# A change to a kernel

A Trainium2 kernel in Tile. Each change is traced through the code before it is run; then its result is given, and at the end why.

## The inputs

From the reference program:

~~~python
kernel_name = 'mk_adj_resnorm_d2_adj_256_572df4'
def setup_inputs(seed: int = 0):
    np.random.seed(seed)
    _w = jnp.asarray
    def _rec_inputs():
        import jax
        import jax.numpy as jnp
        _gk = jax.random.key(seed)
        x = -0.0002928 + 1 * jax.random.normal(jax.random.fold_in(_gk, 1), (16, 1024, 256), jnp.float32)
        _a = jax.random.bernoulli(jax.random.fold_in(_gk, 2), 0.015625, (1024, 1024))
        _a = jnp.logical_or(_a, jnp.swapaxes(_a, -1, -2))
        _a = jnp.logical_or(_a, jnp.eye(1024, dtype=bool))
        _af = _a.astype(jnp.float32)
        _af = _af * jax.random.uniform(jax.random.fold_in(_gk, 3), (1024, 1024), jnp.float32, 0.05, 5.06092)
        adj = _af
        return x, adj
    x, adj = _rec_inputs()
    def _L0_gnn_setup():
        import jax, jax.numpy as jnp
        import numpy as np
        HEADS = 4
        key = jax.random.key(seed)
        k1, k2, k3 = jax.random.split(key, 3)
        B, N, C = (16, 1024, 256)
        x = jax.random.normal(k1, (B, N, C), dtype=jnp.float32)
        para = jnp.ones((1, C, 32, 32), dtype=jnp.float32)
        adj = jax.random.normal(k2, (N, N), dtype=jnp.float32)
        kv_w = jax.random.normal(k3, (C, 2 * C), dtype=jnp.float32) * 0.02
        return {'x': x, 'para': para, 'adj': adj, 'kv_w': kv_w}
    _L0_gnn_all = _L0_gnn_setup()
    _L0_gnn_in = {k: v for k, v in _L0_gnn_all.items() if k in ('para', 'kv_w', )}
    del _L0_gnn_all
    def _L1_gnn_setup():
        import jax, jax.numpy as jnp
        import numpy as np
        N = 6890
        B = 32
        IN_DIM = 256
        HID_DIM = 128
        def _make_adj(key):
            a = jax.random.uniform(key, (N, N), dtype=jnp.float32)
            a = (a < 0.001).astype(jnp.float32)
            a = jnp.maximum(a, a.T)
            deg = jnp.sum(a, axis=1, keepdims=True)
            return a / jnp.maximum(deg, 1.0)
        def _graph_conv(x, adj, w_loop, w_neigh, b):
            loop = jnp.einsum('bnd,dh->bnh', x, w_loop)
            neigh = jnp.einsum('nm,bmh->bnh', adj, jnp.einsum('bnd,dh->bnh', x, w_neigh))
            return loop + neigh + b
        key = jax.random.key(seed)
        k = jax.random.split(key, 8)
        s1 = 1.0 / np.sqrt(IN_DIM)
        s2 = 1.0 / np.sqrt(HID_DIM)
        return {'x': jax.random.normal(k[0], (B, N, IN_DIM), dtype=jnp.float32), 'adj': _make_adj(k[1]), 'w1_loop': jax.random.normal(k[2], (IN_DIM, HID_DIM), dtype=jnp.float32) * s1, 'w1_neigh': jax.random.normal(k[3], (IN_DIM, HID_DIM), dtype=jnp.float32) * s1, 'b1': jnp.zeros((HID_DIM,), dtype=jnp.float32), 'w2_loop': jax.random.normal(k[4], (HID_DIM, IN_DIM), dtype=jnp.float32) * s2, 'w2_neigh': jax.random.normal(k[5], (HID_DIM, IN_DIM), dtype=jnp.float32) * s2, 'b2': jnp.zeros((IN_DIM,), dtype=jnp.float32)}
    _L1_gnn_all = _L1_gnn_setup()
    _L1_gnn_in = {k: v for k, v in _L1_gnn_all.items() if k in ('w1_loop', 'w1_neigh', 'b1', 'w2_loop', 'w2_neigh', 'b2', )}
    del _L1_gnn_all
    return {
        "x": x,
        "adj": adj,
        "L0_gnn_para": _L0_gnn_in["para"],
        "L0_gnn_kv_w": _L0_gnn_in["kv_w"],
        "L1_gnn_w1_loop": _L1_gnn_in["w1_loop"],
        "L1_gnn_w1_neigh": _L1_gnn_in["w1_neigh"],
        "L1_gnn_b1": _L1_gnn_in["b1"],
        "L1_gnn_w2_loop": _L1_gnn_in["w2_loop"],
        "L1_gnn_w2_neigh": _L1_gnn_in["w2_neigh"],
        "L1_gnn_b2": _L1_gnn_in["b2"],
    }
~~~

## The kernel

This version passes the check below. Parts that the changes do not touch are left out, as marked.

~~~python
import math
from contextlib import ExitStack
import concourse.bass as bass
import concourse.tile as tile
from concourse import mybir
from concourse.bass import ts
from concourse.masks import make_identity
from concourse._compat import with_exitstack
F32 = mybir.dt.float32
I32 = mybir.dt.int32
AF = mybir.ActivationFunctionType
ALU = mybir.AluOpType
# ... lines 13 to 28 left out
):
    nc = tc.nc
    B, N, C = x.shape
    P = 128
    NT = N // P
    NC = C // P
    HEADS = 4
    HD = C // HEADS
    HID = w1_loop.shape[1]
    FB = 512
    NJ = N // FB
    TJ = FB // P
    EPS = 1e-5
    EPS2 = EPS / 2.25
# ... lines 43 to 46 left out
    S = 32
    NB = N // S
    LIFT = 32.0
    UNITS = [(pair, j) for pair in range(NC) for j in range(NJ)]
    Q = P // S
    const = ctx.enter_context(tc.tile_pool(name="const", bufs=1))
    xpool = ctx.enter_context(tc.tile_pool(name="xpool", bufs=3))
    work = ctx.enter_context(tc.tile_pool(name="work", bufs=1))
    small = ctx.enter_context(tc.tile_pool(name="small", bufs=4))
    psum = ctx.enter_context(tc.tile_pool(name="psum", bufs=2, space=bass.MemoryType.PSUM))
    dram = ctx.enter_context(tc.tile_pool(name="dram", bufs=2, space=bass.MemoryType.DRAM))
    def big_psum(name):
        return psum.tile([P, N], F32, tag="big", name=name, bufs=3)
    def half_psum(name):
        return big_psum(name)[:, 0:FB]
    def bank_psum(name):
        return psum.tile([P, FB], F32, tag="bank", name=name, bufs=2)
    def load_x(b, name):
        xb = xpool.tile([P, NT, C], F32, tag="x", name=f"x_{name}")
        nc.sync.dma_start(out=xb, in_=x[b].rearrange("(t p) c -> p t c", p=P))
        return xb
    def row_tile(name):
        return work.tile([P, N], F32, tag="row", name=name, bufs=ROWS)
    def load_blocked(b, name):
        tiles = []
        for cc in range(NC):
            t = row_tile(f"xB_{name}_{cc}")
# ... lines 74 to 80 left out
    x_first = xpool.tile([P, NT, C], F32, tag="x", name="x_0")
    kvw_sb = const.tile([P, NC, 2 * C], F32, name="kvw_sb")
    for t0 in range(0, NT, 2):
        nc.sync.dma_start(out=x_first[:, t0:t0 + 2, :],
                          in_=x[0, t0 * P:(t0 + 2) * P, :].rearrange("(t p) c -> p t c", p=P))
    for eng, cols in (nc.scalar, slice(0, C)), (nc.sync, slice(C, 2 * C)):
        eng.dma_start(out=kvw_sb[:, :, cols], in_=kv_w[:, cols].rearrange("(cc p) f -> p cc f", p=P))
    w1l_sb = const.tile([P, NC, HID], F32, name="w1l_sb")
    w1n_sb = const.tile([P, NC, HID], F32, name="w1n_sb")
    w2l_sb = const.tile([HID, C], F32, name="w2l_sb")
    w2n_sb = const.tile([HID, C], F32, name="w2n_sb")
# ... lines 92 to 97 stand in the diff
            a11, a21, a12, a22 = (kvw_sb[:, cc, ts(2 * k + kb, P)] for cc in range(NC) for kb in range(NC))
            s1, s2, s3, s4 = (t[:, ts(4 * k + n, P)] for n in range(4))
            nc.gpsimd.tensor_add(s1, a21, a22)
            nc.gpsimd.tensor_sub(s2, s1, a11)
            nc.gpsimd.tensor_sub(s3, a11, a21)
            nc.gpsimd.tensor_sub(s4, a12, s2)
        nc.sync.dma_start(out=kv_sums, in_=t)
        return t
    def load_weights():
        nc.sync.dma_start(out=w1l_sb, in_=w1_loop.rearrange("(cc p) f -> p cc f", p=P))
        nc.sync.dma_start(out=w1n_sb, in_=w1_neigh.rearrange("(cc p) f -> p cc f", p=P))
        nc.sync.dma_start(out=w2l_sb, in_=w2_loop)
        nc.sync.dma_start(out=w2n_sb, in_=w2_neigh)
        nc.sync.dma_start(out=b1_sb, in_=b1.rearrange("(p o) -> p o", o=1))
        nc.sync.dma_start(out=b2_sb, in_=b2.rearrange("(o f) -> o f", o=1).to_broadcast([P, C]))
        for w in (w2l_sb, w2n_sb, b2_sb):
# ... lines 114 to 119 stand in the diff
    nc.gpsimd.memset(neg_half, -0.5)
    ones_sb = const.tile([P, 1], F32, name="ones_sb")
    nc.gpsimd.memset(ones_sb, 1.0)
    fold = const.tile([P, Q, S], F32, name="fold")
    nc.vector.tensor_reduce(fold[:, 0, :], ident.rearrange("p (i k) -> p k i", k=S), AX.X, ALU.add)
    for a in range(1, Q):
        nc.vector.tensor_copy(fold[:, a, :], fold[:, 0, :])
    c_sums = const.tile([P, S + NT], F32, name="c_sums")
# ... lines 128 to 133 left out
    far_adj = {n: dram.tile([2, P, N], F32, tag=f"adj_{n}", name=f"adjT_{n}", bufs=1)
               for n in (*QUARTERS.values(), 1, 2, 3, 4)}
    def fetch(n, name):
        rows = []
        for h in range(2):
            rows.append(row_tile(f"adj_{n}_{name}_{h}"))
            nc.sync.dma_start(out=rows[h], in_=far_adj[n][h])
        return rows
    def store(n, rows):
        for h in range(2):
            nc.sync.dma_start(out=far_adj[n][h], in_=rows[h])
    def of_rows(rows, k):
        return rows[k // 2][:, ts(k % 2, FB)]
# ... lines 147 to 150 left out
    def adj_sums(quarters, k):
        w11, w12, w21, w22 = (of_rows(quarters[ij], k) for ij in QUARTERS)
        t13, t24 = (row_tile(f"adjT_{n}_{k}") for n in (13, 24))
        t = {1: t13[:, 0:FB], 3: t13[:, FB:N], 2: t24[:, 0:FB], 4: t24[:, FB:N]}
# ... lines 155 to 160 left out
    def adj_blocked(mt):
        t = row_tile(f"adjB_{mt}")
# ... lines 163 to 167 left out
    def channel_major(blocked, name):
        dst = work.tile([P, NC, N], F32, tag="xT", name=name, bufs=2)
        for cc in range(NC):
            nc.vector.transpose(dst[:, cc, :], blocked[cc])
        return dst
    def prepare_first(xb):
        xT = work.tile([P, NC, N], F32, tag="xT", name="xT_0", bufs=2)
        pts = [[half_psum(f"xT_ps_0_{cc}") for cc in range(NC)], [bank_psum(f"xT_ps_1_{cc}") for cc in range(NC)]]
        for j in range(NJ):
# ... lines 177 to 179 left out
            for cc in range(NC):
                (nc.vector.tensor_copy if cc else nc.scalar.copy)(xT[:, cc, ts(j, FB)], pts[j][cc])
        return xT
    def first_sums(xb):
        c_col = small.tile([P, NT], F32, tag="c_col", name="c_col_0", bufs=1)
        for j in range(NJ):
            rows = slice(j * TJ, (j + 1) * TJ)
# ... lines 187 to 195 left out
    def fold_sums(part, name, psum_tile=bank_psum):
        pm = psum_tile(f"{name}_ps")
        nc.tensor.matmul(pm[:, 0:NB], fold.rearrange("p a k -> p (a k)"), part[:, 0, :], start=True, stop=True)
        return pm[:, 0:NB]
    def join(part):
        nc.vector.tensor_add(part[:, 0, :], part[:, 0, :], part[:, 1, :])
    class NodeSums:
# ... lines 203 to 209 left out
        def turn(self):
            self.turned = small.tile([P, S], F32, tag="mean", name=f"c_turned_{self.name}", bufs=2)
            nc.vector.transpose(self.turned, self.square)
        def line(self):
            self.nodes = dram.tile([1, N], F32, tag="line", name=f"line_{self.name}")
            dst = self.nodes.rearrange("o (t a r) -> a (o t) r", a=Q, r=S)
            for a in range(Q):
                nc.sync.dma_start(out=dst[a], in_=self.turned[a * S:a * S + NT, :])
        def row(self):
            self.q.c_row = work.tile([P, N], F32, tag="c_row", name=f"c_row_{self.name}")
            nc.sync.dma_start(out=self.q.c_row, in_=self.nodes.to_broadcast([P, N]))
        def all(self):
            self.turn()
            self.line()
            self.row()
    def statistics(mv, xb, ts_, name):
        for t in ts_:
            st = small.tile([P, nc.vector.BN_STATS_DIM], F32, tag="st", name=f"st_{name}_{t}")
            nc.vector.bn_stats(st, xb[:, t, :])
            nc.vector.bn_aggr(mv[:, t, :], st)
    def reciprocal_deviation(mv, name, eps, count=NT):
        rstd = small.tile([P, NT], F32, tag="rstd", name=f"rstd_{name}", bufs=2)[:, 0:count]
        nc.vector.tensor_scalar_add(rstd, mv[:, :, 1], eps)
        nc.gpsimd.tensor_tensor(rstd, rstd, neg_half[:, 0:count], ALU.pow)
        return rstd
    def normalize(mv, rstd, xb, count=NT):
        for t in range(count):
            nc.vector.tensor_scalar(xb[:, t, :], xb[:, t, :], mv[:, t, 0:1], rstd[:, t:t + 1],
                                    op0=ALU.subtract, op1=ALU.mult)
    def layernorm(xb, name):
        mv = small.tile([P, NT, 2], F32, tag="mv", name=f"mv_{name}", bufs=2)
        statistics(mv, xb, range(NT), name)
        normalize(mv, reciprocal_deviation(mv, name, EPS), xb)
    def by_node(t):
        return t.rearrange("p (bn r) -> p bn r", r=S)
    class BlockedNorm:
        def __init__(self, xB, sums, name):
            self.xB, self.sums, self.name = xB, sums, name
        def mean(self):
            mean = small.tile([P, NB], F32, tag="mean", name=f"mean1_{self.name}", bufs=2)
            nc.vector.tensor_scalar_mul(mean, fold_sums(self.sums, f"sum1_{self.name}"), 1.0 / C)
            for cc in range(NC):
                x_cc = by_node(self.xB[cc])
                nc.vector.tensor_sub(x_cc, x_cc, mean.unsqueeze(2).to_broadcast([P, NB, S]))
        def squares(self):
            self.sq = [row_tile(f"sq_{self.name}_{cc}") for cc in range(NC)]
            for cc in range(NC):
                nc.scalar.activation(self.sq[cc], self.xB[cc], AF.Square)
        def sum_squares(self):
            self.part = small.tile([P, NC, NB], F32, tag="part", name=f"sq_part_{self.name}", bufs=2)
            for cc in range(NC):
                nc.vector.tensor_reduce(self.part[:, cc, :], by_node(self.sq[cc]), AX.X, ALU.add)
            join(self.part)
        def variance(self):
            self.rstd = small.tile([P, NB], F32, tag="rstd1", name=f"rstd1_{self.name}", bufs=2)
            nc.vector.tensor_scalar(self.rstd, fold_sums(self.part, f"sum2_{self.name}", half_psum), 1.0 / C, EPS,
                                    op0=ALU.mult, op1=ALU.add)
            nc.gpsimd.tensor_tensor(self.rstd, self.rstd, neg_half, ALU.pow)
        def scale(self):
            for cc in range(NC):
                x_cc = by_node(self.xB[cc])
                nc.vector.tensor_mul(x_cc, x_cc, self.rstd.unsqueeze(2).to_broadcast([P, NB, S]))
        def spread(self):
            self.x1T = channel_major(self.xB, f"x1T_{self.name}")
            self.nodes = nodes = dram.tile([N, C], F32, tag="x1d", name=f"x1d_{self.name}", bufs=3)
            for cc in range(NC):
                for a in range(Q):
                    c0 = cc * P + a * S
                    nc.sync.dma_start(out=nodes[:, c0:c0 + S].rearrange("(bn k) r -> k bn r", k=S),
                                      in_=by_node(self.xB[cc][a * S:(a + 1) * S, :]))
    def keys(b, xT, between=lambda: None):
        kT = work.tile([P, NC, N], F32, tag="kT", name=f"kT_{b}")
        for kb in range(NC):
            pk = big_psum(f"k_ps_{b}_{kb}")
            for j in range(NJ):
                if kb == 1 and j == 1:
                    between()
# ... lines 287 to 289 left out
            nc.scalar.copy(kT[:, kb, :], pk)
        return kT
    def value_group(b, v, xT, g, copy):
        per = FB // C
        pv = bank_psum(f"v_ps_{b}_{g}")
        for i in range(per):
            for cc in range(NC):
                nc.tensor.matmul(pv[:, ts(i, C)], xT[:, cc, ts(g * per + i, P)], kvw_sb[:, cc, C:2 * C],
                                 start=(cc == 0), stop=(cc == NC - 1))
        copy(v[:, g * per:(g + 1) * per, :], pv.rearrange("p (i c) -> p i c", c=C))
    def values(b, xT, copy=nc.scalar.copy, groups=NT * C // FB):
        v = work.tile([P, NT, C], F32, tag="v", name=f"v_{b}")
        for g in range(groups):
            value_group(b, v, xT, g, copy)
        return v
    class KeysValues:
# ... lines 306 to 310 left out
        def first_sums(self):
            w11, w12, w21, w22 = (self.xT[:, cc, ts(j, FB)] for cc in range(NC) for j in range(NJ))
            t13, t24 = (row_tile(f"K_{self.b}_{k}") for k in range(2))
            t1, t3, t2, t4 = t13[:, 0:FB], t13[:, FB:N], t24[:, 0:FB], t24[:, FB:N]
            nc.vector.tensor_sub(t1, w12, w11)
            nc.vector.tensor_sub(t2, w22, t1)
            self.w = {1: w11, 2: w21, 3: w22, 4: t4, 5: t1, 6: t2, 7: t3}
# ... lines 318 to 322 left out
        def load(self, t=None):
            if t is None:
                t = row_tile(f"kv_sums_{self.b}")
                nc.sync.dma_start(out=t, in_=kv_sums)
            self.a = []
            for k in range(2):
                a11, a21, a12, a22 = (kvw_sb[:, cc, ts(2 * k + kb, P)] for cc in range(NC) for kb in range(NC))
                s1, s2, s3, s4 = (t[:, ts(4 * k + n, P)] for n in range(4))
                self.a.append({1: a11, 2: a12, 3: s4, 4: a22, 5: s1, 6: s2, 7: s3})
        def key(self, n, dst, again=False):
            nc.tensor.matmul(dst, self.a[0][n], self.w[n], start=not again, stop=True, skip_group_check=again)
        def value(self, n, dst, again=False):
# ... lines 335 to 337 left out
        def run(self, between=lambda: None, later=lambda: None):
            self.start()
            self.middle(between, later)
            return self.end()
        def start(self):
# ... lines 343 to 345 left out
            def copies(name):
                s12, s34 = (row_tile(f"{name}snap_{b}_{k}") for k in range(2))
                return s12[:, 0:FB], s12[:, FB:N], s34[:, 0:FB], s34[:, FB:N]
            self.ksnap, self.vsnap = copies("k"), copies("v")
            p1, y1 = self.ksnap[0], self.vsnap[0]
# ... lines 351 to 364 left out
        def middle(self, between, later, sixth=lambda: None, seventh=lambda: None, third=None,
                   copies=(nc.scalar.copy,) * 3):
            b, kT, block, tiles = self.b, self.kT, self.block, self.tiles
            add = nc.vector.tensor_add
            (_, u1, u3, p7), (_, z1, z3, y7) = self.ksnap, self.vsnap
            k_first, v_first = self.k_first, self.v_first
            copy = copies[0]
# ... lines 372 to 376 left out
            copy = copies[1]
# ... lines 378 to 388 left out
            copy = copies[2]
            later()
            def lower():
                add(kT[:, 1, FB:N], u3, p7)
                add(block(1, 1), tiles(z3), tiles(y7))
# ... lines 394 to 403 left out
        def end(self):
            add = nc.vector.tensor_add
# ... lines 406 to 410 left out
    class Queries:
# ... lines 412 to 427 left out
        def likeness(self, t):
            wg = row_tile(f"wg_{self.b}_{t}")
            nc.scalar.activation(wg, self.c_row, AF.Abs, bias=self.c_col[:, t:t + 1], scale=-1.0)
            nc.scalar.activation(wg, wg, AF.Tanh, scale=-0.5 / C)
            self.wg[t] = wg
# ... lines 433 to 449 left out
    class FastQueries(Queries):
# ... lines 451 to 455 left out
        def left(self, eng):
            s12, s34 = (row_tile(f"S_{self.b}_{k}").rearrange("p (s t c) -> p s t c", s=2, c=P) for k in range(2))
            eng.tensor_add(s12[:, 0], self.block(1, 0), self.block(1, 1))
            eng.tensor_sub(s12[:, 1], s12[:, 0], self.block(0, 0))
            eng.tensor_sub(s34[:, 0], self.block(0, 0), self.block(1, 0))
            eng.tensor_sub(s34[:, 1], self.block(0, 1), s12[:, 1])
            self.S = [s12[:, 0], s12[:, 1], s34[:, 0], s34[:, 1]]
        def right(self, k):
# ... lines 464 to 468 left out
            t4 = self.t4[:, ts(k % 2, FB)]
# ... lines 470 to 478 left out
        def step(self, k, halfway=None, at=7):
# ... lines 480 to 485 left out
            t12, t4 = self.T.pop(k)
# ... lines 487 to 495 left out
        def end(self, between, aside):
# ... lines 497 to 500 left out
            add = nc.vector.tensor_add
            p1 = row_tile(f"P1_{self.b}")[:, h0]
# ... lines 503 to 514 left out
        def scale(self):
# ... lines 516 to 518 left out
    class Attention:
# ... lines 520 to 524 left out
        def scores(self, u, first=None, summed=True):
            b, (pair, j) = self.b, UNITS[u]
            self.pr[u] = prs = []
            for mt in range(NT):
# ... lines 529 to 535 left out
                for s in range(2):
                    rows = slice(s * HD, (s + 1) * HD)
# ... lines 538 to 558 left out
        def partial(self, u):
# ... lines 560 to 562 left out
            if u % 2 == 0:
                self.part = small.tile([P, 2, N // S], F32, tag="den_part", name=f"den_part_{b}_{u}", bufs=2)
# ... lines 565 to 569 left out
        def outputs(self, u, psum_tile=bank_psum, turned=True):
# ... lines 571 to 586 left out
        def add(self, *units):
            b, half = self.b, FB // S
            u0, n = units[0], len(units)
            pd = bank_psum(f"den_ps_{b}_{u0}")
            den = pd[:, 0:2 * half * n]
            part = [self.parts.pop(u) for u in units][0]
            nc.tensor.matmul(den, fold.rearrange("p a k -> p (a k)"),
                             part[:, u0 % 2:u0 % 2 + n, :].rearrange("p u k -> p (u k)"), start=True, stop=True)
            den = den.rearrange("p (u s h) -> p u s h", u=n, s=2)
            rden = self.rden[:, u0 * half:(u0 + n) * half].rearrange("p (u h) -> p u h", u=n)
            for s in range(2):
                rows = slice(s * HD, (s + 1) * HD)
                nc.vector.reciprocal(rden[rows], den[rows, :, s, :])
            for k, u in enumerate(units):
                pair, j = UNITS[u]
                o = by_node(self.o.pop(u))
                nc.vector.tensor_mul(o, o, rden[:, k, :].unsqueeze(2).to_broadcast([P, half, S]))
                dst = by_node(self.xB[pair][:, ts(j, FB)])
                nc.vector.tensor_add(dst, dst, o)
                nc.vector.tensor_reduce(self.sums[:, pair, ts(j, half)], dst, AX.X, ALU.add)
            if u == len(UNITS) - 1:
                join(self.sums)
# ... lines 609 to 612 left out
    def safe_attention(b, xb, qT, kT, v):
        for pair in range(NC):
            for j in range(NJ):
                pav = bank_psum(f"zav_{b}_{pair}_{j}")
                den = small.tile([P, TJ, 2], F32, tag="den", name=f"zden_{b}_{pair}_{j}", bufs=2)
                for s in range(2):
                    rows = slice(s * HD, (s + 1) * HD)
# ... lines 620 to 635 left out
                        pT = work.tile([P, FB], F32, tag="row", name=f"zpT_{b}_{pair}_{j}_{s}_{mt}", bufs=ROWS)
# ... lines 637 to 653 left out
    def blocked_of(xb, name):
        tiles = []
        for cc in range(NC):
            t = row_tile(f"x1B_{name}_{cc}")
            dst = t.rearrange("p (t i r) -> p t i r", i=Q, r=S)
# ... lines 659 to 664 left out
    class GraphConv:
# ... lines 666 to 670 left out
        def inner(self):
            b, xT = self.b, self.xT
            p1 = big_psum(f"t1_ps_{b}")
# ... lines 674 to 679 left out
        def loop(self, ph, j, start=False, again=False):
            for cc in range(NC):
                nc.tensor.matmul(ph, w1l_sb[:, cc, :], self.xT[:, cc, ts(j, FB)],
                                 start=(start and cc == 0), stop=False, skip_group_check=again)
        def relu(self, j, src):
            if j == 0:
                self.h1T = row_tile(f"h1T_{self.b}")
            nc.scalar.activation(self.h1T[:, ts(j, FB)], src, AF.Relu, bias=b1_sb, scale=1.0 / LIFT)
        def first(self, quarters, between=None):
            for j in range(NJ):
                ph = half_psum(f"h1_ps_{self.b}_{j}")
                self.loop(ph, j, start=True)
                for mt in range(NT):
                    if (j, mt) == (0, TJ) and between:
                        between()
                    nc.tensor.matmul(ph, self.t1[:, mt, :], adj_block(mt // TJ, j, mt % TJ, quarters),
                                     start=False, stop=(mt == NT - 1))
                self.relu(j, ph)
        def turn_blocks(self):
            h1B = row_tile(f"h1B_{self.b}")
            nc.vector.transpose(h1B, self.h1T)
            self.h1d = dram.tile([N, HID], F32, tag="h1d", name=f"h1d_{self.b}", bufs=2)
# ... lines 702 to 704 left out
        def load_h1(self):
            self.h1 = row_tile(f"h1_{self.b}")
            nc.sync.dma_start(out=self.h1.rearrange("p (t f) -> p t f", f=HID),
                              in_=self.h1d.rearrange("(t p) f -> p t f", p=P))
        def turn(self, j):
            if j == 0:
                self.h1 = row_tile(f"h1_{self.b}")
            pt = half_psum(f"h1n_ps_{self.b}_{j}")
            for i in range(TJ):
                nc.tensor.transpose(pt[:, ts(i, P)], self.h1T[:, ts(j * TJ + i, P)], ident)
            nc.scalar.copy(self.h1[:, ts(j, FB)], pt)
# ... lines 716 to 719 left out
        def second(self, quarters, between=None):
            self.uT = row_tile(f"uT_{self.b}")
            self.pu = [bank_psum(f"u_ps_{self.b}_{j}") for j in range(NJ)]
            for j, pu in enumerate(self.pu):
                self.neighbours(j, pu, range(TJ), quarters)
                if j and between:
                    between()
                self.neighbours(j, pu, range(TJ, NT), quarters)
                nc.scalar.copy(self.uT[:, ts(j, FB)], pu)
        def outer(self, g, per, p2, onto=False):
            for i in range(per):
                t = g * per + i
                first = not onto and i % (FB // C) == 0
                nc.tensor.matmul(p2[:, ts(i, C)], self.uT[:, ts(t, P)], w2n_sb, start=first, stop=False,
                                 skip_group_check=not first)
                nc.tensor.matmul(p2[:, ts(i, C)], self.h1T[:, ts(t, P)], w2l_sb, start=False, stop=True,
                                 skip_group_check=not first)
        def residual(self, g, per, p2):
            z = row_tile(f"z_{self.b}_{g}")[:, 0:per * C].rearrange("p (i c) -> p i c", c=C)
            nc.vector.tensor_add(z, p2.rearrange("p (i c) -> p i c", c=C),
                                 b2_sb.unsqueeze(1).to_broadcast([P, per, C]))
            rows = self.x[:, g * per:(g + 1) * per, :]
            nc.vector.scalar_tensor_tensor(rows, z, 0.0, rows, op0=ALU.max, op1=ALU.add)
        def last(self):
            per = N // C
            filled = []
            for g in range(NT // per):
                p2 = big_psum(f"h2_ps_{self.b}_{g}")
                self.outer(g, per, p2)
# ... lines 749 to 757 stand in the diff
            nc.sync.dma_start(out=dst.rearrange("(t p) c -> p t c", p=P), in_=self.x)
        def finish_aside(self, dst):
            shift = small.tile([P, NT], F32, tag="shift", name=f"shift_{self.b}", bufs=1)
            nc.vector.scalar_tensor_tensor(shift, self.mv[:, :, 0], -1.0, self.rstd, op0=ALU.mult, op1=ALU.mult)
            for t in range(NT):
                nc.scalar.activation(self.x[:, t, :], self.x[:, t, :], AF.Identity, bias=shift[:, t:t + 1],
                                     scale=self.rstd[:, t:t + 1])
            nc.sync.dma_start(out=dst.rearrange("(t p) c -> p t c", p=P), in_=self.x)
        def ending(self, dst, quarters, aside, filled):
            def bias(bank, *tiles):
                banks[tiles] = bank[:, 0:len(tiles) * C]
                for i, t in enumerate(tiles):
                    banks[t] = bank[:, ts(i, C)]
                bank = bank[:, 0:len(tiles) * C].rearrange("p (i c) -> p i c", c=C)
                nc.scalar.copy(bank, b2_sb.unsqueeze(1).to_broadcast([P, len(tiles), C]))
            def products(*tiles):
                for t in tiles:
                    nc.tensor.matmul(banks[t], self.uT[:, ts(t, P)], w2n_sb, start=False, stop=False,
                                     skip_group_check=True)
                    nc.tensor.matmul(banks[t], self.h1T[:, ts(t, P)], w2l_sb, start=False, stop=True,
                                     skip_group_check=True)
            def deviations(*tiles):
                n, rows = len(tiles), self.x[:, tiles[0]:tiles[-1] + 1, :]
                e = small.tile([P, 4 * per], F32, tag="mv_e", name=f"mv_e_{tiles[0]}", bufs=3)
                mv = e[:, 0:2 * n].rearrange("p (t s) -> p t s", s=2)
                rstd, shift = (e[:, (2 + k) * per:(2 + k) * per + n] for k in range(2))
                sums = banks[tiles[0]] if n == 1 else banks[tiles]
                nc.vector.scalar_tensor_tensor(rows, sums.rearrange("p (i c) -> p i c", c=C), 0.0, rows,
                                               op0=ALU.max, op1=ALU.add)
                statistics(mv, rows, range(n), f"e{tiles[0]}")
                nc.vector.tensor_scalar_add(rstd, mv[:, :, 1], EPS2)
                nc.gpsimd.tensor_tensor(rstd, rstd, neg_half[:, 0:n], ALU.pow)
                return tiles, mv, rstd, shift
            def leave(tiles, mv, rstd, shift):
                nc.vector.tensor_scalar_mul(shift, mv[:, :, 0], -1.0)
                nc.gpsimd.tensor_mul(shift, shift, rstd)
                for i, t in enumerate(tiles):
                    nc.scalar.activation(self.x[:, t, :], self.x[:, t, :], AF.Identity, bias=shift[:, i:i + 1],
                                         scale=rstd[:, i:i + 1])
                t0, n = tiles[0], len(tiles)
                nc.sync.dma_start(out=dst[t0 * P:(t0 + n) * P, :].rearrange("(t p) c -> p t c", p=P),
                                  in_=self.x[:, t0:t0 + n, :])
            per = FB // C
            banks, first = {}, []
            def half():
                bias(self.pu[0], 0, 1)
                bias(filled[1], 2, 3)
                bias(filled[0], 4, 5)
                aside()
                products(0, 1)
                first.append(deviations(0, 1))
                products(2)
                first.append(deviations(2))
            self.second(quarters, half)
            bias(self.pu[1], 6)
            bias(self.pu[0], 7)
            for stats in first:
# ... lines 815 to 825 left out
            _, mv, rstd, _ = deviations(7)
            normalize(mv, rstd, self.x[:, 7:8, :], 1)
            nc.sync.dma_start(out=dst[7 * P:8 * P, :], in_=self.x[:, 7, :])
    class Joined:
        def __init__(self, c1, c2):
            self.c1, self.c2, self.b = c1, c2, c1.b
            self.far = {}
        def fetch(self, *names):
            for n in names:
                self.far[n] = fetch(n, self.b)
        def left(self, eng):
            t1 = [self.c1.t1[:, j * TJ:(j + 1) * TJ, :] for j in range(2)]
            h1 = [self.c2.h1[:, ts(j, FB)].rearrange("p (t f) -> p t f", f=HID) for j in range(2)]
            s12, s34 = (row_tile(f"R_{self.b}_{k}").rearrange("p (s t f) -> p s t f", s=2, f=HID) for k in range(2))
            eng.tensor_add(s12[:, 0], h1[0], h1[1])
            eng.tensor_sub(s12[:, 1], s12[:, 0], t1[0])
# ... lines 842 to 855 stand in the diff
            first, third, second = (half_psum(f"hu_ps_{b}_{i}") for i in range(3))
            s12, s34 = (row_tile(f"snap_{b}_{k}") for k in range(2))
            p1, u1, u3, p7 = s12[:, 0:FB], s12[:, FB:N], s34[:, 0:FB], s34[:, FB:N]
            c1.loop(third, 0, start=True)
            self.product(1, first, start=True)
            nc.scalar.copy(p1, first)
            turn_to(1)
# ... lines 863 to 868 stand in the diff
            turn_to(6)
            self.product(7, second, start=True)
            nc.scalar.copy(p7, second)
            turn_to(7)
            self.product(5, first, again=True)
            nc.scalar.copy(u3, first)
# ... lines 875 to 886 stand in the diff
        for _ in range(16):
            nc.tensor.transpose(idle[:, 0:P], ident, ident)
        xT = prepare_first(x_first)
        q = Queries(0, x_first)
        for t in range(NT):
            q.load(t)
        kv = KeysValues(0, xT)
        kv.first_sums()
# ... lines 895 to 898 left out
        tiles = {mt: adj_blocked(mt) for mt in (0, TJ, 1)}
        load_weights()
        def first_weights():
            q.c_row, q.c_col = first_row(c_col), c_col
            q.likeness(0)
        kv.start()
        kv.middle(lambda: None, lambda: None, lambda: (first_weights(), kv.second_sums(), q.likeness(1)),
                  lambda: q.times_adj(0), lambda: q.times_adj(1), (nc.scalar.copy, nc.vector.tensor_copy, nc.vector.tensor_copy))
# ... lines 907 to 909 left out
        def turn_adj(mts):
            for mt in mts:
                i, k = mt // TJ, mt % TJ
                src = tiles.pop(mt)
                for j in range(NJ):
                    if k % 2 == 0:
                        quarters[i, j].append(row_tile(f"adjT_{i}{j}_{k // 2}"))
                    nc.vector.transpose(adj_block(i, j, k, quarters), src[:, ts(j, FB)])
# ... lines 918 to 931 left out
        for b in range(B):
            more = b + 1 < B
            att = Attention(b, xB, qT, kT, v)
            c1, c2, c3 = (convs.get(b - k) for k in (1, 2, 3))
            both = Joined(c1, c2) if c2 else None
            if c1 and more:
                xb, blocked = coming
            if c2:
                c2.load_h1()
            if more:
                q = (FastQueries if c1 else Queries)(b + 1, xb)
# ... lines 943 to 946 left out
            def weigh_first():
# ... lines 948 to 950 left out
            def two_units(pair, before_first=lambda: None, before_second=lambda: None):
                u = NJ * pair
                att.outputs(u, half_psum, turned=False)
                before_first()
                att.turn(u)
                att.outputs(u + 1, turned=False)
                before_second()
                att.turn(u + 1)
            if more and not c1:
                att.both_scores(0)
                NodeSums(q, xb, str(b + 1)).all()
                two_units(0)
                att.both_scores(1)
# ... lines 964 to 967 left out
            elif more and not both:
                att.scores(0)
                att.outputs(0)
                NodeSums(q, xb, str(b + 1)).all()
                kv = KeysValues(b + 1, channel_major(blocked, f"xT_{b + 1}"))
                att.scores(1)
                kv.sums()
                att.add(0)
                att.outputs(1)
                for t in (0, TJ):
                    q.load(t)
                c1.inner()
                q.left(nc.gpsimd)
                for t in (0, TJ):
                    q.likeness(t)
                for ij, n in QUARTERS.items():
                    store(n, quarters[ij])
                c1.first(quarters, lambda: (att.add(1), adj_sums(quarters, 1), adj_sums(quarters, 2), weigh_first()))
                c1.turn_blocks()
                att.scores(2)
                att.outputs(2)
                for t in (1, TJ + 1):
                    q.load(t)
                    q.likeness(t)
                    q.times_adj(t)
                att.scores(3)
                for t in (2, TJ + 2, 3, TJ + 3):
                    q.load(t)
                for t in (2, TJ + 2, 3, TJ + 3):
                    q.likeness(t)
                q.right(1)
                att.add(2)
                att.outputs(3)
            elif more:
                att.both_scores(0, summed=False)
                nodes = NodeSums(q, xb, str(b + 1))
                att.collect(1, 1, 2, 3)
                nodes.turn()
                att.collect(1, *range(4, NT))
                att.partial(1)
                both.fetch("00", "10")
                c2.load_x()
# ... lines 1010 to 1015 stand in the diff
                nodes.line()
                both.fetch(1)
                nodes.row()
                for t in (0, TJ):
                    q.load(t)
# ... lines 1021 to 1033 stand in the diff
                for t in order:
                    q.load(t)
                for t in order:
                    q.likeness(t)
                def weigh_second():
                    q.times_adj(1)
                    q.times_adj(TJ + 1)
                    q.right(1)
                two_units(1, before_second=weigh_second)
            else:
                att.both_scores(0)
                two_units(0)
                att.both_scores(1)
                two_units(1, before_second=lambda: att.add(0, 1))
            norm = BlockedNorm(xB, att.sums, str(b))
            if more and not c1:
# ... lines 1050 to 1052 left out
                for t in range(3, NT):
                    q.likeness(t)
# ... lines 1055 to 1058 left out
                att.add(0, 1)
                q.step(1)
                q.times_adj(5)
                att.add(2, 3)
                att.watch()
# ... lines 1064 to 1071 left out
                norm.mean()
                norm.squares()
                norm.sum_squares()
                q.step(5)
                q.step(6)
                norm.variance()
                kv.sums()
                kv.load()
                xB = load_blocked(b + 1, f"a{b + 1}")
                q.step(7)
                qT = q.end()
                load_next()
                kT, v = kv.run(later=lambda: (norm.scale(), norm.spread(), turn_adj((2, 3))))
                turn_adj((5, 6, 7))
# ... lines 1086 to 1091 stand in the diff
                q.load_para()
                kv.load()
                q.step(3)
                qT = q.end(norm.sum_squares, norm.squares)
                xB = load_blocked(b + 1, f"a{b + 1}")
                load_next()
                kT, v = kv.run(norm.variance, q.scale)
                att.watch()
                if not c2:
                    adj_sums(quarters, 3)
                norm.scale()
                norm.spread()
            else:
                c2.load_x()
                both.fetch("00", "10", 2, 3)
                c1.inner()
# ... lines 1108 to 1116 stand in the diff
        both = Joined(c1, c2)
        both.fetch("00", "10", 2, 3, 1, 4, "11")
        quarters = fetch_quarters("e", both.far)
        c2.load_x()
        c1.inner()
        both.left(nc.vector)
        c4.moments()
        c4.finish(out[B - 4])
        c1.load_x()
        both.run({2: (c3.moments,), 7: (lambda: c3.finish(out[B - 3]),), 4: (lambda: c1.turn(0),)})
        filled = c2.last()
        c1.turn(1)
        c2.moments()
        c1.ending(out[B - 1], quarters, lambda: c2.finish_aside(out[B - 2]), filled)
    with tc.manual_schedule():
        run()
    good = small.tile([P, 2], F32, tag="good", name="good", bufs=1)
    ext = small.tile([P, 2], F32, tag="ext", name="ext", bufs=1)
# ... lines 1135 to 1139 left out
    pn = bank_psum("good_ps")
    nc.tensor.matmul(pn[0:1, 0:1], good[:, 0:1], ones_sb, start=True, stop=True)
    n_good = small.tile([1, 1], I32, tag="n_good", name="n_good", bufs=1)
    nc.vector.tensor_copy(n_good, pn[0:1, 0:1])
    count = nc.values_load(n_good[0:1, 0:1])
    with tc.If(count < P):
        with tc.For_i(0, B, 1) as b:
# ... lines 1147 to 1161 left out
            conv.first(quarters)
            for j in range(NJ):
                conv.turn(j)
            conv.second(quarters)
            conv.last()
            conv.moments()
            conv.finish(out[b])
# ... lines 1169 to 1191 left out
~~~

## The check

Each version is built for the chip and then run in the instruction-level simulator with its race detector on. The run must end, and the outputs must be finite and agree with the reference within bounds. A version can fail by a data race, a semaphore race, a deadlock, NaN or inf, wrong values, a read of memory that it has not written, or a refusal by the build. The simulator fills memory that was never written with NaN and refuses most reads of bytes that still belong to an earlier tile. Tile gives a tile its slot at its first write; tiles of one tag take their slots in the order in which the code first writes them, while other ready work may be reordered; a deadlock over slots is found when the kernel is built.

## Change 1, to the kernel above

~~~diff
--- before.py
+++ after.py
@@ -92,6 +92,7 @@
     b1_sb = const.tile([HID, 1], F32, name="b1_sb")
     b2_sb = const.tile([P, C], F32, name="b2_sb")
     kv_sums = dram.tile([P, N], F32, tag="kv_sums", name="kv_sums", bufs=1)
+    w2_sums = dram.tile([P, 5 * P], F32, tag="w2_sums", name="w2_sums", bufs=1)
     def sum_kv_weights():
         t = row_tile("kv_sums")
         for k in range(2):
@@ -114,6 +115,15 @@
             nc.gpsimd.tensor_scalar_mul(w, w, 1.0 / 3.0)
         for w in (w1l_sb, w1n_sb):
             nc.gpsimd.tensor_scalar_mul(w, w, LIFT)
+        t = row_tile("w2_sums")
+        (b11, b12), (b21, b22) = ((w[:, ts(0, P)], w[:, ts(1, P)]) for w in (w2n_sb, w2l_sb))
+        t1, t2, t3, t4, b2_step = (t[:, ts(n, P)] for n in range(5))
+        nc.gpsimd.tensor_sub(t1, b12, b11)
+        nc.gpsimd.tensor_sub(t2, b22, t1)
+        nc.gpsimd.tensor_sub(t3, b22, b12)
+        nc.gpsimd.tensor_sub(t4, b21, t2)
+        nc.gpsimd.tensor_sub(b2_step, b2_sb[:, ts(1, P)], b2_sb[:, ts(0, P)])
+        nc.sync.dma_start(out=w2_sums, in_=t[:, 0:5 * P])
     ident = const.tile([P, P], F32, name="ident")
     make_identity(nc, ident)
     neg_half = const.tile([P, NB], F32, name="neg_half")
@@ -749,9 +759,63 @@
                 self.residual(g, per, p2)
                 filled.append(p2)
             return filled
+        def load_sums(self):
+            self.w2 = row_tile(f"w2_sums_{self.b}")
+            nc.sync.dma_start(out=self.w2[:, 0:5 * P], in_=w2_sums)
+            self.b2_step = self.w2[:, ts(4, P)]
+        def block_sums(self, base, lower):
+            s12, s34 = (row_tile(f"last_{self.b}_{k}") for k in range(2))
+            self.low, self.up = self.uT[:, FB:N], self.uT[:, 0:FB]
+            s1, s2, s3, s4 = s12[:, 0:FB], s12[:, FB:N], s34[:, 0:FB], s34[:, FB:N]
+            lower()
+            nc.gpsimd.tensor_add(s1, self.h1T[:, FB:N], self.low)
+            base()
+            nc.vector.tensor_sub(s2, s1, self.up)
+            nc.vector.tensor_sub(s4, self.h1T[:, 0:FB], s2)
+            nc.vector.tensor_sub(s3, self.up, self.low)
+            t1, t2, t3, t4 = (self.w2[:, ts(n, P)] for n in range(4))
+            self.factors = {1: (self.up, w2n_sb[:, ts(0, P)]), 2: (self.h1T[:, 0:FB], w2l_sb[:, ts(0, P)]),
+                            3: (s4, w2l_sb[:, ts(1, P)]), 4: (self.h1T[:, FB:N], t4), 5: (s1, t1), 6: (s2, t2), 7: (s3, t3)}
+        def seventh_part(self, n, dst, start=False):
+            a, w = self.factors[n]
+            for t in range(TJ):
+                first = start and t == 0
+                nc.tensor.matmul(dst[:, ts(t, P)], a[:, ts(t, P)], w, start=first, stop=True, skip_group_check=not first)
+        def settle(self, i, j, src):
+            rows = self.x[:, ts(i, TJ), ts(j, P)]
+            nc.vector.scalar_tensor_tensor(rows, src.rearrange("p (t c) -> p t c", c=P), 0.0, rows,
+                                           op0=ALU.max, op1=ALU.add)
+        def last_products(self, a, c):
+            name = f"h2_{self.b}"
+            d = bank_psum(f"{name}_ps")
+            snaps = [row_tile(f"{name}_{k}") for k in range(2)]
+            p1, u2, u3 = snaps[0][:, 0:FB], snaps[0][:, FB:N], snaps[1][:, 0:FB]
+            self.seventh_part(1, a)
+            nc.scalar.copy(p1, a)
+            self.seventh_part(2, d, start=True)
+            nc.vector.tensor_add(p1, p1, d)
+            self.settle(0, 0, p1)
+            self.seventh_part(6, a)
+            nc.scalar.copy(u2, a)
+            self.seventh_part(5, c)
+            self.seventh_part(7, a)
+            nc.scalar.copy(u3, a)
+            nc.vector.tensor_add(u3, u3, c)
+            self.settle(1, 1, u3)
+            def rest():
+                self.seventh_part(4, a)
+                self.settle(1, 0, a)
+                self.seventh_part(3, c)
+                nc.vector.tensor_add(u2, u2, c)
+                self.settle(0, 1, u2)
+            return rest
         def moments(self):
+            self.statistics()
+            self.deviation()
+        def statistics(self):
             self.mv = small.tile([P, NT, 2], F32, tag="mv", name=f"mv_{self.b}", bufs=2)
             statistics(self.mv, self.x, range(NT), f"g{self.b}")
+        def deviation(self):
             self.rstd = reciprocal_deviation(self.mv, f"g{self.b}", EPS2)
         def finish(self, dst):
             normalize(self.mv, self.rstd, self.x)
@@ -842,14 +906,16 @@
             eng.tensor_sub(s34[:, 0], t1[0], h1[0])
             eng.tensor_sub(s34[:, 1], t1[1], s12[:, 1])
             self.x = {1: t1[0], 2: t1[1], 3: s34[:, 1], 4: h1[1], 5: s12[:, 0], 6: s12[:, 1], 7: s34[:, 0]}
-        def product(self, n, dst, start=False, again=False):
+        def product(self, n, dst, start=False, again=False, steps=range(TJ)):
             rows = self.far[{1: "00", 2: "10", 3: "11", 4: 4, 5: 1, 6: 2, 7: 3}[n]]
-            for k in range(TJ):
+            for k in steps:
                 nc.tensor.matmul(dst, self.x[n][:, k, :], of_rows(rows, k),
                                  start=(start and k == 0), stop=(k == TJ - 1), skip_group_check=again)
-        def run(self, between=None):
+        def run(self, between=None, last=False):
             c1, c2, b = self.c1, self.c2, self.b
             between = between or {}
+            def bias(bank, row):
+                nc.scalar.copy(bank.rearrange("p (t c) -> p t c", c=P), row.unsqueeze(1).to_broadcast([P, TJ, P]))
             def turn_to(n):
                 for f in between.get(n, ()):
                     f()
@@ -863,6 +929,9 @@
             self.product(2, third)
             nc.vector.tensor_add(p1, p1, third)
             turn_to(2)
+            if last:
+                bias(third, b2_sb[:, ts(0, P)])
+                c2.load_sums()
             self.product(6, first, again=True)
             nc.scalar.copy(u1, first)
             c1.relu(0, p1)
@@ -875,12 +944,26 @@
             turn_to(5)
             self.product(4, second, again=True)
             c2.uT = row_tile(f"uT_{c2.b}")
-            nc.vector.tensor_add(c2.uT[:, 0:FB], u1, second)
-            nc.gpsimd.tensor_add(c2.uT[:, FB:N], u3, p7)
+            add_upper = lambda: nc.vector.tensor_add(c2.uT[:, 0:FB], u1, second)
+            add_lower = lambda: nc.gpsimd.tensor_add(c2.uT[:, FB:N], u3, p7)
+            if not last:
+                add_upper()
+                add_lower()
+                turn_to(4)
+                c1.loop(first, 1, again=True)
+                self.product(3, first, again=True)
+                c1.relu(1, first)
+                turn_to(3)
+                return
+            c2.block_sums(add_upper, add_lower)
+            bias(second, c2.b2_step)
             turn_to(4)
             c1.loop(first, 1, again=True)
-            self.product(3, first, again=True)
+            self.product(3, first, again=True, steps=range(0, TJ // 2))
+            rest = c2.last_products(third, second)
+            self.product(3, first, again=True, steps=range(TJ // 2, TJ))
             c1.relu(1, first)
+            rest()
             turn_to(3)
     def run():
         idle = bank_psum("idle")
@@ -1010,6 +1093,9 @@
                 def next_xT():
                     ready["xT"] = channel_major(blocked, f"xT_{b + 1}")
                 two_units(0, before_second=next_xT)
+                q.left(nc.gpsimd)
+                if c3:
+                    c3.statistics()
                 kv = KeysValues(b + 1, ready["xT"])
                 kv.sums()
                 both.fetch(2, 3)
@@ -1021,13 +1107,9 @@
                 both.fetch(4, "11")
                 c1.inner()
                 both.left(nc.gpsimd)
-                both.run({1: (lambda: q.left(nc.gpsimd),),
-                          2: (lambda: att.add(0, 1),),
-                          6: (lambda: q.likeness(0), lambda: c3 and c3.moments()),
-                          7: (lambda: q.likeness(TJ),),
-                          5: (weigh_first,),
-                          4: (lambda: c3 and c3.finish(out[b - 3]),)})
-                c2.last()
+                both.run({1: (lambda: q.likeness(0),),
+                          2: (lambda: att.add(0, 1), lambda: q.likeness(TJ), lambda: c3 and c3.deviation(), weigh_first)},
+                         last=True)
                 c1.turn_blocks()
                 att.both_scores(1)
                 order = (1, TJ + 1, 2, TJ + 2, 3, TJ + 3)
@@ -1086,6 +1168,8 @@
             elif more:
                 q.pair(2)
                 q.step(0)
+                if c3:
+                    c3.finish_aside(out[b - 3])
                 q.step(1, lambda: att.add(*((2, 3) if both else (3,))), 5)
                 q.pair(3)
                 q.step(2, norm.mean)
@@ -1108,9 +1192,8 @@
                 both.left(nc.gpsimd)
                 both.fetch(1, 4, "11")
                 both.run({1: (lambda: att.add(2, 3), att.watch), 6: (norm.mean, norm.squares, norm.sum_squares),
-                          5: (norm.variance,), 4: (norm.scale, norm.spread)})
+                          5: (norm.variance,), 4: (norm.scale, norm.spread)}, last=True)
                 c1.turn(0)
-                c2.last()
                 c1.turn(1)
             convs[b] = GraphConv(b, norm.x1T, norm.nodes)
         c1, c2, c3, c4 = (convs[B - k] for k in (1, 2, 3, 4))
~~~

### Trace

1. Diff, hunk by hunk.
 - A DRAM tile `w2_sums` [128, 640] is added.
 - `load_weights` gains a "row" tile with four weight combinations and a bias step, made on GpSimd and stored by DMA.
 - `GraphConv` gains `load_sums`, `block_sums`, `seventh_part`, `settle` and `last_products` (five "row" tiles, one "bank" PSUM tile). `moments` is split into `statistics` and `deviation`.
 - `Joined.product` gets `steps`. `Joined.run` gets `last`, which reuses the PSUM tiles `third` and `second` for the last layer.
 - In the steady branch `q.left` and `c3.statistics` move up, the `between` dictionary shrinks, and `c2.last()` goes.
 - `c3.finish_aside` is added after `q.step(0)`.
 - In the branch for the last batch, `both.run(..., last=True)` keeps its callbacks and `c2.last()` goes.

2. `load_weights`. The additions follow the line `nc.gpsimd.tensor_scalar_mul(w, w, 1.0 / 3.0)` over `(w2l_sb, w2n_sb, b2_sb)`, so they combine scaled weights. The shapes are [128,128] slices of [HID, C] = [128,256], and the five slices fill columns 0 to 639 of a 1024-column row tile. All operands are SBUF, which GpSimd may use. Columns 640 to 1023 are never written, and the DMA takes only `t[:, 0:5 * P]`. `load_sums` reads back the same 640 columns, and `self.w2` is sliced only for n = 0..4. No unwritten byte is read here.

3. Does the algebra hold? Take A11 = `up`, A12 = h1T upper, A21 = `low`, A22 = h1T lower.
 - s1 = A21+A22, s2 = s1−A11, s3 = A11−A21, s4 = A12−s2.
 - t1 = b12−b11, t2 = b22−t1, t3 = b22−b12, t4 = b21−t2.
 - With `a` seeded by bias b0: `p1` = b0+P1, then +P2, which is C11.
 - After part 6, `u2` = b0+P1+P6. After part 7, `u3` = b0+P1+P6+P7. `c` = (b1−b0)+P5, so `u3`+`c` is C22 with b1.
 - Part 4 onto `a` gives U3+P4 with the sign already folded into t4, which is C21. Part 3 onto `c` gives C12 after `u2` is added.

 The four quadrants are right, and `settle(i, j)` writes node half i and channel half j.

4. Does seeding by ScalarE survive the next matmul? The Trainium skill's PSUM page says ScalarE writes leave the `has_written` bits alone, and that a matmul without `first_mm` accumulates where a bit is set. `third` was opened by `c1.loop(third, 0, start=True)` over all 512 columns and `second` by `self.product(7, second, start=True)`. Both banks have every bit set, so `seventh_part(1, a)` and `seventh_part(5, c)` add onto the bias. `d` opens with `start and t == 0`; its bits for t = 1..3 are clear and those parts overwrite. Values are sound.

5. Split `product(3, first, ...)`: `steps=range(0, 2)` then `range(2, 4)`, with `stop` at k = 3 only and `again=True`. The bits in `first` stay set between the halves because `last_products` writes `a`, `c` and `d`, none of which is `first`. `relu(1, first)` follows the second half. Closed.

6. Which PSUM slots does `run` now hold, and for how long? The line is `first, third, second = (half_psum(f"hu_ps_{b}_{i}") for i in range(3))`, and `half_psum` returns `big_psum(name)[:, 0:FB]`, tag "big", `bufs=3`. Each half tile therefore occupies a whole "big" slot, and the three take all three slots once `second` is written by product 7.
 Before the change, the last access of `third` was `nc.vector.tensor_add(p1, p1, third)`, just before `turn_to(2)`; from there one slot was free.
 After it, with `last=True`:
 - `third` is written by `bias(third, ...)`, then used in `last_products(third, second)` and in `rest()`.
 - `second` is written by product 4 and by `bias(second, ...)`, and used up to `rest()`.
 - `first` is used up to `c1.relu(1, first)`.

 From product 7 to near the end of `run`, no "big" slot is free.

7. Does any callback ask for a "big" tile in that window? Steady branch: `{1: q.likeness(0), 2: att.add(0, 1), q.likeness(TJ), c3.deviation, weigh_first}`. `att.add` takes `bank_psum`; `likeness` and `deviation` take none; `weigh_first` is left out but precedes product 7, so `second` is not yet written there. There is nothing visible against this branch.

8. Last batch: `6: (norm.mean, norm.squares, norm.sum_squares), 5: (norm.variance,), 4: (norm.scale, norm.spread)`. `norm.mean` calls `fold_sums` with its default `bank_psum`, tag "bank", which the three tiles do not touch. `norm.variance` calls `fold_sums(self.part, f"sum2_{self.name}", half_psum)`. That is a fourth "big" tile, first written by a TensorE matmul at `turn_to(5)`.
 Code order there is: product 7 into `second`, `turn_to(7)`, product 5 into `first`, `turn_to(5)`, product 4 into `second`, and the rest.
 At the `sum2` matmul all three slots belong to live tiles. The earliest release is one of these:
 - `first`, after `product(3, first, ...)` and `relu`.
 - `third`, after `seventh_part(4, a)` and `settle(1, 0, a)`.
 - `second`, after `seventh_part(3, c)`.

 All need TensorE instructions written after the `sum2` matmul.

9. Could those later matmuls run first? `run()` is traced under `with tc.manual_schedule():`, so the written order stands on TensorE, whose matmuls start and complete in program order by the Trainium skill's TensorE page. The `sum2` matmul waits for a slot, product 4 stands behind it, and the slot waits for product 4's successors. The vector side closes the same ring: `tensor_scalar(self.rstd, ...)` in `variance` reads `sum2`, and `add_upper` and every `settle` stand behind it on VectorE. If reordering were allowed past the blocked matmul, product 4 has no data dependence on it; that is the only way out, and the manual schedule speaks against it.

10. The branch is reached: B = 16, b = 15, `more` is false, and its body uses `both`, `c1` and `c2`, all present. Before the change the same callback found the slot of `third` free, which agrees with the passing version.

11. Remaining places. Row pressure grows by `q.left`'s two tiles before the fetches and by `w2`, `last` and `h2` tiles inside `run`; `ROWS` is in lines left out, so the total cannot be formed. `finish_aside` reads `self.mv` and `self.rstd`, written by `statistics` and `deviation` earlier in the same iteration, and writes `out[b - 3]` as `finish` did. `s1` on GpSimd reads `self.low` after `lower()` writes it on the same engine, and Tile tracks that dependence. These close or stay unproved.

12. Forecast. The arithmetic and accumulation bits hold. The fault is the fourth "big" tile of `norm.variance` in the last batch while `first`, `third` and `second` stay live: a slot wait on instructions behind itself, which the build should report as a deadlock. Row-slot pressure, if it fails too, would have the same form.

Verdict before the run: it deadlocks (chance of passing: 5 in 100).

### Result

The version deadlocked.

~~~text
DeadlockException: Deadlock detected!
Tile sum2_15_ps_12448 (needed by I-12449, InstMatmult from kernel.py::208) is waiting for a slot of tag 'big' of pool 'psum' (bufs=3); all of that tag's slots are held by hu_ps_14_0_12383, hu_ps_14_1_12384, hu_ps_14_2_12385.
If the tiles on a line above must be live at the same time, raise bufs= for their tag or give some of them another tag.
  line 1270, in kernel: with _tile.TileContext(nc) as tc:
~~~

## Trying a fix

Step 8 found this fault: sum2_15_ps is the tile that norm.variance takes at turn_to(5), and hu_ps_14_0, hu_ps_14_1 and hu_ps_14_2 are first, third and second, which hold all three slots of tag 'big'.

~~~diff
--- before.py
+++ after.py
@@ -271,7 +271,7 @@
                 nc.vector.tensor_reduce(self.part[:, cc, :], by_node(self.sq[cc]), AX.X, ALU.add)
             join(self.part)
-        def variance(self):
+        def variance(self, psum_tile=half_psum):
             self.rstd = small.tile([P, NB], F32, tag="rstd1", name=f"rstd1_{self.name}", bufs=2)
-            nc.vector.tensor_scalar(self.rstd, fold_sums(self.part, f"sum2_{self.name}", half_psum), 1.0 / C, EPS,
+            nc.vector.tensor_scalar(self.rstd, fold_sums(self.part, f"sum2_{self.name}", psum_tile), 1.0 / C, EPS,
                                     op0=ALU.mult, op1=ALU.add)
             nc.gpsimd.tensor_tensor(self.rstd, self.rstd, neg_half, ALU.pow)
@@ -1193,5 +1193,5 @@
                 both.fetch(1, 4, "11")
                 both.run({1: (lambda: att.add(2, 3), att.watch), 6: (norm.mean, norm.squares, norm.sum_squares),
-                          5: (norm.variance,), 4: (norm.scale, norm.spread)}, last=True)
+                          5: (lambda: norm.variance(bank_psum),), 4: (norm.scale, norm.spread)}, last=True)
                 c1.turn(0)
                 c1.turn(1)
~~~

In the last batch sum2 moves to tag "bank", whose two slots serve the den tile, sum1, sum2 and then d, each released by an earlier VectorE read. Other callers keep half_psum. The remaining risk is a second fault hidden behind this one: "row" slots in the last batch, where two sq tiles join the five new ones under an unprinted ROWS. That risk looks small, since five products have released ten fetched rows by then. Chance of passing: 82 in 100.

The patched version passed the check.

The run confirms that the wait on tag "big" is gone and that the check found no second fault; the row-slot doubt is settled for this build only, and the patched version was not run on a chip. The patch cures the fault for the check and gives up no part of the change. The forecast's "five products have released ten fetched rows by then" fits `turn_to(5)`; the sq tiles come at `turn_to(6)`, after three products and six rows. Of the five new row tiles only the one of `load_sums` is first written before the sq tiles; `norm.sum_squares`, at the same `turn_to(6)`, is written before the other four. The forecast's account of tag "bank" also rests on left-out lines, among them the body of `att.watch`, which is called before `norm.mean`.

## Why change 1 failed

The deciding rule, that a tile waits at its first write until its tag has a free slot, comes from the check's description and the message. Under `tc.manual_schedule()` every release stood behind the blocked matmul, so the wait could not end.

On a chip. The build stops while the instructions are being ordered, so no program exists and nothing reaches a chip.

The trace in hindsight. Steps 6, 8 and 9 decided it, and they hold.

Step 11 is inexact where it says "`q.left`'s two tiles before the fetches": `both.fetch("00", "10")` stands before the moved `q.left(nc.gpsimd)`, and only `both.fetch(2, 3)` and later fetches follow it.

Step 7 leans on `weigh_first`, whose body is left out. Step 9 rests in part on how the manual schedule orders TensorE; the message bears out the wait. The doubt over row slots in step 11 is settled by the patched version, which leaves those tiles alone and passes.

To carry over. When a change lengthens the life of tiles that fill every slot of a tag, check all code written inside that span, callbacks and helpers in every branch included, for a further tile of the same tag. Such a tile deadlocks when every release that could free a slot for it is ordered behind its first write.
